# A change to a kernel

A Trainium2 kernel in Tile for eight cores. Each change is traced through the code before it is run; then its result is given, and at the end why.

## The inputs

From the reference program:

~~~python
kernel_name = 'mk_conv_seq_d1_conv_nchw256_86b073'
~~~

The reference program's inputs, by name, type and shape, before any split over the cores:

~~~text
x: bfloat16 [32, 256, 56, 56]
L0_conv_w1: bfloat16 [128, 128, 3, 3]
L0_conv_w2: bfloat16 [128, 128, 3, 3]
L0_conv_bn1_gamma: bfloat16 [128]
L0_conv_bn1_beta: bfloat16 [128]
L0_conv_bn1_mean: bfloat16 [128]
L0_conv_bn1_var: bfloat16 [128]
L0_conv_bn2_gamma: bfloat16 [128]
L0_conv_bn2_beta: bfloat16 [128]
L0_conv_bn2_mean: bfloat16 [128]
L0_conv_bn2_var: bfloat16 [128]
L0_conv_move0_bias: bfloat16 [128]
L0_conv_move1_bias: bfloat16 [128]
~~~

## The kernel

This version passes the check below.

~~~python
from concourse import mybir, bass
from concourse.libnrt import PhysicalAddress, logical_to_physical_core_id
from concourse.kernels.custom_comms.operand import get_peer_info
from concourse.masks import make_identity
BF = mybir.dt.bfloat16
F32 = mybir.dt.float32
OP = mybir.AluOpType
ACTF = mybir.ActivationFunctionType
EPS = 1e-5
NI = 4
HW = 56 * 56
CH = HW // 2
NCHUNK = 7 + 3 * NI
SLOTS = 4
ROWS = 7
G = 56 // ROWS
N = ROWS * 56
def input_shard_spec():
    return {}
def addr(arm, lg):
    return PhysicalAddress.from_phys(
        logical_to_physical_core_id(lg, arm.node_id_4), node_id=arm.node_id_4
    )
def kernel(tc, ins, outs):
    nc = tc.nc
    out = outs[0]
    x = ins["x"]
    ov = out.rearrange("(s k) (j f) h w -> k f j s (h w)", k=NI, f=4)
    pid = nc.sync.partition_id()
    root = pid == 0
    with (
        tc.sbuf_pool(name="const", bufs=1) as cst,
        tc.sbuf_pool(name="data", bufs=1) as dat,
        tc.sbuf_pool(name="work", bufs=3) as wk,
        tc.sbuf_pool(name="landp", bufs=SLOTS) as lp,
        tc.psum_pool(name="ps", bufs=5) as pp,
        tc.psum_pool(name="pss", bufs=1) as pss,
    ):
        A = [dat.tile([128, HW], BF, name=f"a{k}") for k in range(NI)]
        X2 = [[dat.tile([128, CH], BF, name=f"x2{k}{h}") for h in range(2)] for k in range(NI)]
        PU = [[dat.tile([128, CH], BF, name=f"pu{k}{h}") for h in range(2)] for k in range(NI // 2)]
        BA = [dat.tile([128, 58, 58], BF, name=f"ba{k}") for k in range(2)]
        BX = [dat.tile([128, 58, 58], BF, name=f"bx{k}") for k in range(2)]
        FA = dat.tile([128, HW], BF, name="fa")
        FX = dat.tile([128, CH], BF, name="fx")
        ident = cst.tile([128, 128], BF, name="ident")
        make_identity(nc, ident[:])
        prm = cst.tile([8, 128], BF, name="prm")
        prb = cst.tile([2, 128], BF, name="prb")
        pub = cst.tile([128, 2], BF, name="pub")
        w1r = cst.tile([128, 1152], BF, name="w1r")
        w2r = cst.tile([128, 1152], BF, name="w2r")
        xf = x.rearrange("b c h w -> b c (h w)")
        worker, feeder = pid != 0, pid == 1
        apid = nc.scalar.partition_id()
        aworker = apid != 0
        gfeeder = nc.gpsimd.partition_id() == 1
        def own(k, lo, hi, p=pid):
            return xf[bass.ds(p * NI + k, 1), lo:hi, :].rearrange("o c f -> (o c) f")
        def half(h):
            return slice(CH * h, CH * h + CH)
        def load_pu(i, h, b, q=nc.sync, p=pid, **kw):
            q.dma_start(
                out=PU[i][h][64 * b : 64 * b + 64, :], in_=own(2 * i + b, 192, 256, p)[:, half(h)], **kw
            )
        def load_x2(k, q=nc.sync, p=pid, **kw):
            for h in range(2):
                q.dma_start(out=X2[k][h][64:128, :], in_=own(k, 128, 192, p)[:, half(h)], **kw)
        def vec(n):
            return ins["L0_conv_" + n].rearrange("(o c) -> o c", o=1)
        bu0 = ins["L0_conv_move0_bias"].rearrange("(c o) -> c o", o=1)[64:128]
        bo1 = ins["L0_conv_move1_bias"].rearrange("(c t) -> c t", t=2)[:, 1:2]
        w2v = ins["L0_conv_w2"].rearrange("(j t) i h w -> t j (i h w)", t=2)
        def bias_pu(i, h):
            p = PU[i][h][:]
            nc.vector.tensor_scalar(p, p, pubf[:, 0:1], pubf[:, 1:2], OP.add, OP.add)
        def bias_x2(k, h):
            p = X2[k][h][64:128, :]
            nc.vector.tensor_scalar(p, p, b0x, None, OP.add)
        def border(t):
            nc.vector.memset(t[:, 0:1, :], 0.0)
            nc.vector.memset(t[:, 57:58, :], 0.0)
            nc.vector.memset(t[:, 1:57, 0:1], 0.0)
            nc.vector.memset(t[:, 1:57, 57:58], 0.0)
        pubf = cst.tile([128, 2], F32, name="pubf")
        def signs1():
            wb = cst.tile([128, 9, 128], BF, name="wb")
            i = w1r[:].rearrange("p (c k) -> p k c", k=9)
            nc.vector.tensor_scalar(wb[:], i, 0.0, 0.5, OP.is_ge, OP.subtract)
            return wb
        def signs2(wb, k):
            o = wb[:].rearrange("p k (t j) -> p k t j", t=2)
            i = w2r[:].rearrange("p (j t k) -> p k t j", t=2, k=9)
            nc.vector.tensor_scalar(o[:, k], i[:, k], 0.0, 0.5, OP.is_ge, OP.subtract)
        def turn(wb):
            pt = pss.tile([128, 2, 8, 128], BF, name="pt")
            ptf = pt[:].rearrange("p a b c -> p (a b) c")
            for k in range(9):
                nc.tensor.transpose(ptf[:, k], wb[:, k], ident[:])
            return ptf
        def copy_out(ptf, nm):
            wT = cst.tile([128, 9, 128], BF, name=f"wT{nm}")
            nc.vector.tensor_copy(wT[:, 0:5], ptf[:, 0:5])
            nc.scalar.copy(wT[:, 5:9], ptf[:, 5:9])
            return wT
        def binarize(dst, src, r0, r1):
            nc.vector.tensor_scalar(
                dst[:, 1 + r0 : 1 + r1, 1:57],
                src.rearrange("p (h w) -> p h w", w=56),
                0.0, 0.5, OP.is_ge, OP.subtract,
            )
        def binarize_a(k, h):
            binarize(BA[k % 2], A[k][:, half(h)], 28 * h, 28 * h + 28)
        b0x = b1e = s1 = c1 = s2 = c2 = hi1 = lo1 = w1T = w2T = None
        def conv(wT, src, g):
            ps = pp.tile([128, ROWS, 56], F32, name="ps")
            for k in range(9):
                dy, dx = divmod(k, 3)
                nc.tensor.matmul(
                    ps[:], lhsT=wT[:, k], rhs=src[:, ROWS * g + dy : ROWS * g + dy + ROWS, dx : dx + 56],
                    start=(k == 0), stop=(k == 8),
                )
            return ps
        gp = nc.gpsimd
        SYNC = mybir.DependencyInfo(mybir.DependencyClass.Sync, mybir.DependencyReason.DATA)
        def route(src, dst):
            i = get_peer_info(src, dst)
            return i.peer_pid, i.peer_routing_id, i.peer_dma_mask
        def arms():
            for arm in gp.switch_core_id(n=256):
                r = arm.logical % 8
                yield arm, r, [addr(arm, arm.logical - r + q) for q in range(8)]
        def signal(sem, local, arm, to, release):
            p, rid, mask = route(arm.pa, to)
            gp.remote_sem_update(sem, local, p, rid, mask & -mask, release=release)
        def transfer(dst, src, sem, local, arm, to):
            p, rid, mask = route(arm.pa, to)
            gp.remote_dma(dst, src, sem, local, p, rid, mask)
            return mask.bit_count()
        def top_up(sem, n):
            if n:
                gp.sem_inc(sem, n)
        slots = []
        told, outs_, now, issued, seen = (
            tc.alloc_semaphore(n) for n in ("told", "out", "now", "issued", "seen")
        )
        ends = {told: 0, outs_: 0}
        def credit():
            i = len(slots)
            land = lp.tile([128, 7, CH], BF, name="land")
            cr = tc.alloc_semaphore(f"credit{i}")
            slots.append((land, cr))
            ends[told] += 7
            with tc.tile_critical(name=f"credit{i}", done={(now, 1): [land[:]]}):
                gp.clobber_nop([gp.lower_ap(land[:])])
                gp.sem_inc(now, 1)
                for arm, r, peers in arms():
                    if r == 0:
                        for q in range(1, 8):
                            signal(cr, told, arm, peers[q], [land[:]])
                    else:
                        top_up(told, 7)
        stores = []
        def store(land, parts):
            done = []
            for dst, src in parts:
                d = nc.sync.dma_start(out=dst, in_=src, cond=root)
                if len(stores) >= 2:
                    for e in stores[-2]:
                        tc.add_manual_dep(d.ins, e.ins.name, SYNC)
                done.append(d)
            stores.append(done)
        sent = [0]
        def send(tile, pieces, parts, credits=0):
            i = sent[0]
            sent[0] += 1
            while len(slots) < credits:
                credit()
            if i == len(slots):
                slots.append((lp.tile([128, 7, CH], BF, name="land"), None))
            land, cr = slots[i]
            got = tc.alloc_semaphore(f"got{i}")
            out_ = outs_
            n = len(pieces)
            ends[out_] += 16 * n
            with tc.tile_critical(
                name=f"send{i}", done={(issued, 1): [land[:], tile[:]]}
            ):
                gp.clobber_nop([gp.lower_ap(land[:])])
                gp.keepalive_nop([gp.lower_ap(src) for _, _, src in pieces])
                for arm, r, peers in arms():
                    if r:
                        if cr is not None:
                            gp.wait_ge(cr, 1)
                        m = 0
                        for p0, p1, src in pieces:
                            w = src.shape[-1]
                            m += transfer(land[p0:p1, r - 1, 0:w], src, got, out_, arm, peers[0])
                        top_up(out_, 16 * n - m)
                        top_up(got, 80 * n)
                    else:
                        top_up(out_, 16 * n)
                gp.sem_inc(issued, 1)
            with tc.tile_critical(name=f"arrived{i}", done={(seen, 1): [land[:]]}):
                nc.sync.clobber_nop([nc.sync.lower_ap(land[:])])
                nc.sync.wait_ge(got, 80 * n)
                nc.sync.sem_inc(seen, 1)
            store(land, parts(land))
        fsem = {}
        def fed_parts(k):
            if k == 0:
                return [(PU[1][h][:], FA[:, half(h)]) for h in range(2)] + [(w2r[:], w2r[:])]
            parts = [(A[k][:], FA[:])]
            return parts + [(X2[k][h][64:128, :], FX[64 * h : 64 * h + 64, :]) for h in range(2)]
        def fed_tiles(k):
            if k == 0:
                return [PU[1][0][:], PU[1][1][:], w2r[:]]
            return [A[k][:], X2[k][0][:], X2[k][1][:]]
        def feed(k):
            got, out_, done = (tc.alloc_semaphore(f"f{n}{k}") for n in ("got", "out", "issued"))
            fsem[k] = got, out_
            parts = fed_parts(k)
            with tc.tile_critical(name=f"feed{k}", done={(done, 1): fed_tiles(k) + [FA[:], FX[:]][: 1 + (k > 0)]}):
                gp.clobber_nop([gp.lower_ap(d) for d, _ in parts])
                gp.keepalive_nop([gp.lower_ap(d) for _, d in parts])
                for arm, r, peers in arms():
                    if r == 1:
                        assert 48 == sum(transfer(d, f, got, out_, arm, peers[0]) for d, f in parts)
                    else:
                        top_up(out_, 48)
                    if r:
                        top_up(got, 48)
                gp.sem_inc(done, 1)
        def fed(k):
            met = tc.alloc_semaphore(f"fed{k}")
            with tc.tile_critical(name=f"fed{k}", done={(met, 1): fed_tiles(k)}):
                gp.clobber_nop([gp.lower_ap(d) for d, _ in fed_parts(k)])
                gp.wait_ge(fsem[k][0], 48)
                gp.sem_inc(met, 1)
        def stage(k):
            if k == 0:
                for h in range(2):
                    for b in range(2):
                        nc.sync.dma_start(
                            out=FA[64 * b : 64 * b + 64, half(h)], in_=xf[2 + b, 192:256, half(h)], cond=feeder
                        )
                return
            free = tc.alloc_semaphore(f"free{k}")
            with tc.tile_critical(name=f"free{k}", done={(free, 1): [FA[:], FX[:]]}):
                gp.clobber_nop([gp.lower_ap(t[:]) for t in (FA, FX)])
                gp.wait_ge(fsem[k - 1][1], 48)
                gp.sem_inc(free, 1)
            gp.dma_start(out=FA[:], in_=xf[k, 0:128, :], cond=gfeeder)
            for h in range(2):
                gp.dma_start(
                    out=FX[64 * h : 64 * h + 64, :], in_=xf[k, 128:192, half(h)], cond=gfeeder
                )
        def load(k):
            nc.sync.dma_start(out=A[k][:], in_=own(k, 0, 128), cond=worker)
            load_x2(k, cond=worker)
        def st(dst, src):
            nc.sync.dma_start(out=dst, in_=src, cond=root)
        def send_p(i, h, c0, c1_, credits=0):
            cs = slice(CH * h + c0, CH * h + c1_)
            def parts(land):
                return [
                    (ov[2 * i + b, 3][:, 1:, cs], land[64 * b : 64 * b + 64, :, 0 : c1_ - c0])
                    for b in range(2)
                ]
            send(PU[i][h], [(0, 128, PU[i][h][:, c0:c1_])], parts, credits)
        def own_p(i, h):
            for b in range(2):
                st(ov[2 * i + b, 3][:, 0, half(h)], PU[i][h][64 * b : 64 * b + 64, :])
        def send_q(k, credits):
            def parts(land):
                return [(ov[k, 1][:, 1:, half(h)], land[64 * h : 64 * h + 64]) for h in range(2)]
            a = A[k]
            send(a, [(64 * h, 64 * h + 64, a[64:128, half(h)]) for h in range(2)], parts, credits)
            st(ov[k, 1][:, 0, :], a[64:128, :])
        def send_r(k, h, credits):
            x2 = X2[k][h]
            def parts(land):
                return [(ov[k, 2 * q][:, 1:, half(h)], land[64 * q : 64 * q + 64]) for q in range(2)]
            send(x2, [(0, 128, x2[:])], parts, credits)
            for q in range(2):
                st(ov[k, 2 * q][:, 0, half(h)], x2[64 * q : 64 * q + 64, :])
        def evict(ps, s, c):
            t = wk.tile([128, N], F32, name="t")
            nc.scalar.activation(
                t[:], ps[:].rearrange("p h w -> p (h w)"), ACTF.Identity, bias=c[:], scale=s[:]
            )
            return t
        def conv1(k, hook=None, ready=()):
            a, bx = A[k], BX[k % 2]
            ready = list(ready)
            for g in range(G):
                cs = slice(N * g, N * g + N)
                x2 = X2[k][g // (G // 2)][:, N * (g % (G // 2)) : N * (g % (G // 2)) + N]
                t = evict(ready.pop(0) if ready else conv(w1T, BA[k % 2], g), s1, c1)
                nc.vector.tensor_tensor(a[:, cs], t[:], a[:, cs], OP.add)
                nc.vector.tensor_scalar(x2[0:64], a[0:64, cs], 1.0, -1.0, OP.min, OP.max)
                nc.vector.tensor_scalar(
                    a[64:128, cs], a[64:128, cs], hi1[64:128], lo1[64:128], OP.min, OP.max
                )
                binarize(bx, x2, ROWS * g, ROWS * g + ROWS)
                if hook:
                    hook(g)
        def conv2(k, credits, hook=None):
            bx = BX[k % 2]
            for g in range(G):
                x2 = X2[k][g // (G // 2)][:, N * (g % (G // 2)) : N * (g % (G // 2)) + N]
                t = evict(conv(w2T, bx, g), s2, c2)
                nc.vector.tensor_tensor(x2, t[:], x2, OP.add)
                nc.vector.tensor_scalar(x2, x2, 1.0, -1.0, OP.min, OP.max)
                if g == G // 2 - 1:
                    send_r(k, 0, credits[0])
                if hook:
                    hook(g)
            send_r(k, 1, credits[1])
        with tc.manual_schedule():
            nc.scalar.dma_start(
                out=w1r[:], in_=ins["L0_conv_w1"].rearrange("o i h w -> o (i h w)")
            )
            load_pu(0, 0, 0)
            load_pu(0, 0, 1, nc.scalar, apid)
            for h in range(2):
                nc.gpsimd.dma_start(out=pub[64 * h : 64 * h + 64, 0:1], in_=bu0)
                nc.gpsimd.dma_start(out=pub[64 * h : 64 * h + 64, 1:2], in_=bo1)
            for h in range(2):
                nc.sync.dma_start(out=A[0][:, half(h)], in_=own(0, 0, 128)[:, half(h)])
            for i, n in enumerate(["move0_bias", "move1_bias"]):
                nc.scalar.dma_start(out=prb[i : i + 1, :], in_=vec(n))
            def load_bn(m, base):
                for i, n in enumerate(["gamma", "beta", "mean", "var"]):
                    nc.gpsimd.dma_start(out=prm[base + i : base + i + 1, :], in_=vec(f"bn{m}_{n}"))
            load_bn(1, 0)
            load_pu(0, 1, 0)
            load_pu(0, 1, 1, nc.scalar, apid)
            border(BA[0])
            nc.vector.tensor_copy(pubf[:], pub[:])
            bias_pu(0, 0)
            wb1 = signs1()
            binarize_a(0, 0)
            w1T = copy_out(turn(wb1), "1")
            binarize_a(0, 1)
            load_x2(0, nc.scalar, apid)
            for t in range(2):
                nc.scalar.dma_start(out=w2r[64 * t : 64 * t + 64, :], in_=w2v[t], cond=aworker)
            own_p(0, 0)
            send_p(0, 0, 0, 392)
            for b in range(2):
                load_pu(1, 0, b, cond=worker)
            send_p(0, 0, 392, 784)
            load_bn(2, 4)
            bias_pu(0, 1)
            for b in range(2):
                load_pu(1, 1, b, cond=worker)
            send_p(0, 0, 784, CH)
            stage(0)
            load(1)
            own_p(0, 1)
            send_p(0, 1, 0, 784)
            load(2)
            feed(0)
            first = [conv(w1T, BA[0], g) for g in range(2)]
            pq = pss.tile([128, 6, 16], F32, name="pq")
            pr2 = prm[:].rearrange("r (j t) -> r t j", t=2)
            prb2 = prb[:].rearrange("r (j t) -> r t j", t=2)
            def columns(q, c0, rows, lo, hi):
                nc.tensor.matmul(
                    pq[0:64, q, c0 : c0 + rows], lhsT=lo, rhs=ident[0:rows, 0:rows], start=True, stop=True
                )
                nc.tensor.matmul(
                    pq[64:128, q, c0 : c0 + rows], lhsT=hi, rhs=ident[0:rows, 0:rows], start=True, stop=True
                )
            bl, bu, be, bo = prb[:, 0:64], prb[:, 64:128], prb2[:, 0], prb2[:, 1]
            for q, h in enumerate((bu, bo, bl, be)):
                columns(q, 0, 2, h, h)
            bv = cst.tile([128, 4, 2], F32, name="bv")
            nc.vector.tensor_copy(bv[:], pq[:, 0:4, 0:2])
            b0x, b1e = bv[64:128, 2, 0:1], bv[64:128, 3, 1:2]
            pq2 = pss.tile([128, 6, 16], F32, name="pq")
            pq = pq2
            columns(4, 0, 8, prm[:, 0:64], prm[:, 64:128])
            columns(5, 0, 8, pr2[:, 0], pr2[:, 1])
            pv = cst.tile([128, 2, 8], F32, name="pv")
            nc.vector.tensor_copy(pv[:], pq[:, 4:6, 0:8])
            sd = cst.tile([128, 2], F32, name="sd")
            for q in range(2):
                nc.vector.tensor_scalar(sd[:, q : q + 1], pv[:, q, 4 * q + 3 : 4 * q + 4], EPS, None, OP.add)
            nc.scalar.activation(sd[:], sd[:], ACTF.Sqrt)
            nc.vector.reciprocal(sd[:], sd[:])
            def bn_vectors(q, nm):
                inv = cst.tile([128, 1], F32, name=f"inv{nm}")
                s = cst.tile([128, 1], F32, name=f"s{nm}")
                c = cst.tile([128, 1], F32, name=f"c{nm}")
                gamma, beta, mean = (pv[:, q, 4 * q + i : 4 * q + i + 1] for i in range(3))
                nc.vector.tensor_tensor(inv[:], gamma, sd[:, q : q + 1], OP.mult)
                nc.vector.tensor_scalar(s[:], inv[:], 4.0, None, OP.mult)
                nc.vector.tensor_tensor(c[:], mean, inv[:], OP.mult)
                nc.vector.tensor_tensor(c[:], beta, c[:], OP.subtract)
                return s, c
            s1, c1 = bn_vectors(0, "1")
            s2, c2 = bn_vectors(1, "2")
            hi1 = cst.tile([128, 1], F32, name="hi1")
            lo1 = cst.tile([128, 1], F32, name="lo1")
            nc.vector.memset(hi1[0:64], 1.0)
            nc.vector.memset(lo1[0:64], -1.0)
            nc.vector.tensor_scalar(hi1[64:128], b1e, 1.0, None, OP.add)
            nc.vector.tensor_scalar(lo1[64:128], b1e, -1.0, None, OP.add)
            nc.vector.tensor_tensor(c1[64:128], c1[64:128], b1e, OP.add)
            border(BX[0])
            for h in range(2):
                bias_x2(0, h)
            send_p(0, 1, 784, CH, 5)
            load(3)
            fed(0)
            bias_pu(1, 0)
            send_p(1, 0, 0, CH, 6)
            own_p(1, 0)
            stage(1)
            wb2 = cst.tile([128, 9, 128], BF, name="wb2")
            turned = []
            def first_hook(g):
                if g == 5:
                    turned.append(copy_out(turn(wb2), "2"))
                if g == 1:
                    bias_pu(1, 1)
                    send_p(1, 1, 0, CH, 7)
                    own_p(1, 1)
                    feed(1)
                if g == 3:
                    border(BA[1])
                    border(BX[1])
                if g < 3:
                    for k in range(3 * g, 3 * g + 3):
                        signs2(wb2, k)
            def prepare(k):
                def hook(g):
                    if g in (2, 4):
                        binarize_a(k, g // 2 - 1)
                    if g in (5, 6):
                        bias_x2(k, g - 5)
                return hook
            conv1(0, first_hook, first)
            w2T = turned[0]
            send_q(0, 9)
            fed(1)
            stage(2)
            def second_hook(g):
                prepare(1)(g)
                if g == 5:
                    feed(2)
            conv2(0, (10, 11), second_hook)
            fed(2)
            stage(3)
            conv1(1, prepare(2))
            send_q(1, 12)
            feed(3)
            conv1(2)
            send_q(2, 13)
            fed(3)
            conv2(1, (14, 15), prepare(3))
            conv1(3)
            send_q(3, 17)
            conv2(2, (18, 19))
            conv2(3, (19, 19))
            fin = tc.alloc_semaphore("fin")
            with tc.tile_critical(name="fin", done={(fin, 1): [FA[:], FX[:]]}):
                gp.keepalive_nop([gp.lower_ap(FA[:]), gp.lower_ap(FX[:])])
                for sem, n in [*ends.items()] + [(fsem[k][1], 48) for k in fsem]:
                    gp.wait_ge(sem, n)
                gp.sem_inc(fin, 1)
~~~

## The check

Each version is built for the chip and then run in the instruction-level simulator with its race detector on. The run must end, and the outputs must be finite and agree with the reference within bounds. A version can fail by a data race, a semaphore race, a deadlock, NaN or inf, wrong values, a read of memory that it has not written, or a refusal by the build. The simulator fills memory that was never written with NaN and refuses most reads of bytes that still belong to an earlier tile. Tile gives a tile its slot at its first write; tiles of one tag take their slots in the order in which the code first writes them, while other ready work may be reordered; a deadlock over slots is found when the kernel is built.

## Change 1, to the kernel above

~~~diff
--- before.py
+++ after.py
@@ -53,8 +53,6 @@
         xf = x.rearrange("b c h w -> b c (h w)")
         worker, feeder = pid != 0, pid == 1
         apid = nc.scalar.partition_id()
-        aworker = apid != 0
-        gfeeder = nc.gpsimd.partition_id() == 1
         def own(k, lo, hi, p=pid):
             return xf[bass.ds(p * NI + k, 1), lo:hi, :].rearrange("o c f -> (o c) f")
         def half(h):
@@ -171,12 +169,12 @@
                 done.append(d)
             stores.append(done)
         sent = [0]
-        def send(tile, pieces, parts, credits=0):
+        def send(tile, pieces, parts):
             i = sent[0]
             sent[0] += 1
-            while len(slots) < credits:
+            while i and len(slots) < min(i + 2, NCHUNK):
                 credit()
-            if i == len(slots):
+            while i == 0 and len(slots) < SLOTS:
                 slots.append((lp.tile([128, 7, CH], BF, name="land"), None))
             land, cr = slots[i]
             got = tc.alloc_semaphore(f"got{i}")
@@ -207,25 +205,26 @@
                 nc.sync.sem_inc(seen, 1)
             store(land, parts(land))
         fsem = {}
+        def staged(k):
+            if k == 2:
+                return [A[3][:], X2[3][0][64:128, :], X2[3][1][64:128, :]]
+            return [FA[:], FX[0:64, :], FX[64:128, :]]
+        def stage_tiles(k):
+            return [A[3][:], X2[3][0][:], X2[3][1][:]] if k == 2 else [FA[:], FX[:]]
         def fed_parts(k):
-            if k == 0:
-                return [(PU[1][h][:], FA[:, half(h)]) for h in range(2)] + [(w2r[:], w2r[:])]
-            parts = [(A[k][:], FA[:])]
-            return parts + [(X2[k][h][64:128, :], FX[64 * h : 64 * h + 64, :]) for h in range(2)]
+            return [A[k][:], X2[k][0][64:128, :], X2[k][1][64:128, :]]
         def fed_tiles(k):
-            if k == 0:
-                return [PU[1][0][:], PU[1][1][:], w2r[:]]
             return [A[k][:], X2[k][0][:], X2[k][1][:]]
         def feed(k):
             got, out_, done = (tc.alloc_semaphore(f"f{n}{k}") for n in ("got", "out", "issued"))
             fsem[k] = got, out_
-            parts = fed_parts(k)
-            with tc.tile_critical(name=f"feed{k}", done={(done, 1): fed_tiles(k) + [FA[:], FX[:]][: 1 + (k > 0)]}):
-                gp.clobber_nop([gp.lower_ap(d) for d, _ in parts])
-                gp.keepalive_nop([gp.lower_ap(d) for _, d in parts])
+            dst, src = fed_parts(k), staged(k)
+            with tc.tile_critical(name=f"feed{k}", done={(done, 1): fed_tiles(k) + stage_tiles(k)}):
+                gp.clobber_nop([gp.lower_ap(d) for d in dst])
+                gp.keepalive_nop([gp.lower_ap(d) for d in src])
                 for arm, r, peers in arms():
                     if r == 1:
-                        assert 48 == sum(transfer(d, f, got, out_, arm, peers[0]) for d, f in parts)
+                        assert 48 == sum(transfer(d, f, got, out_, arm, peers[0]) for d, f in zip(dst, src))
                     else:
                         top_up(out_, 48)
                     if r:
@@ -234,54 +233,47 @@
         def fed(k):
             met = tc.alloc_semaphore(f"fed{k}")
             with tc.tile_critical(name=f"fed{k}", done={(met, 1): fed_tiles(k)}):
-                gp.clobber_nop([gp.lower_ap(d) for d, _ in fed_parts(k)])
+                gp.clobber_nop([gp.lower_ap(d) for d in fed_parts(k)])
                 gp.wait_ge(fsem[k][0], 48)
                 gp.sem_inc(met, 1)
+        def free(k):
+            left = tc.alloc_semaphore(f"free{k}")
+            with tc.tile_critical(name=f"free{k}", done={(left, 1): stage_tiles(k)}):
+                nc.sync.clobber_nop([nc.sync.lower_ap(t) for t in staged(k)])
+                nc.sync.wait_ge(fsem[k][1], 48)
+                nc.sync.sem_inc(left, 1)
         def stage(k):
-            if k == 0:
-                for h in range(2):
-                    for b in range(2):
-                        nc.sync.dma_start(
-                            out=FA[64 * b : 64 * b + 64, half(h)], in_=xf[2 + b, 192:256, half(h)], cond=feeder
-                        )
-                return
-            free = tc.alloc_semaphore(f"free{k}")
-            with tc.tile_critical(name=f"free{k}", done={(free, 1): [FA[:], FX[:]]}):
-                gp.clobber_nop([gp.lower_ap(t[:]) for t in (FA, FX)])
-                gp.wait_ge(fsem[k - 1][1], 48)
-                gp.sem_inc(free, 1)
-            gp.dma_start(out=FA[:], in_=xf[k, 0:128, :], cond=gfeeder)
-            for h in range(2):
-                gp.dma_start(
-                    out=FX[64 * h : 64 * h + 64, :], in_=xf[k, 128:192, half(h)], cond=gfeeder
-                )
+            a, lo, hi = staged(k)
+            nc.sync.dma_start(out=a, in_=xf[k, 0:128, :], cond=feeder)
+            for h, d in enumerate((lo, hi)):
+                nc.sync.dma_start(out=d, in_=xf[k, 128:192, half(h)], cond=feeder)
         def load(k):
             nc.sync.dma_start(out=A[k][:], in_=own(k, 0, 128), cond=worker)
             load_x2(k, cond=worker)
         def st(dst, src):
             nc.sync.dma_start(out=dst, in_=src, cond=root)
-        def send_p(i, h, c0, c1_, credits=0):
+        def send_p(i, h, c0, c1_):
             cs = slice(CH * h + c0, CH * h + c1_)
             def parts(land):
                 return [
                     (ov[2 * i + b, 3][:, 1:, cs], land[64 * b : 64 * b + 64, :, 0 : c1_ - c0])
                     for b in range(2)
                 ]
-            send(PU[i][h], [(0, 128, PU[i][h][:, c0:c1_])], parts, credits)
+            send(PU[i][h], [(0, 128, PU[i][h][:, c0:c1_])], parts)
         def own_p(i, h):
             for b in range(2):
                 st(ov[2 * i + b, 3][:, 0, half(h)], PU[i][h][64 * b : 64 * b + 64, :])
-        def send_q(k, credits):
+        def send_q(k):
             def parts(land):
                 return [(ov[k, 1][:, 1:, half(h)], land[64 * h : 64 * h + 64]) for h in range(2)]
             a = A[k]
-            send(a, [(64 * h, 64 * h + 64, a[64:128, half(h)]) for h in range(2)], parts, credits)
+            send(a, [(64 * h, 64 * h + 64, a[64:128, half(h)]) for h in range(2)], parts)
             st(ov[k, 1][:, 0, :], a[64:128, :])
-        def send_r(k, h, credits):
+        def send_r(k, h):
             x2 = X2[k][h]
             def parts(land):
                 return [(ov[k, 2 * q][:, 1:, half(h)], land[64 * q : 64 * q + 64]) for q in range(2)]
-            send(x2, [(0, 128, x2[:])], parts, credits)
+            send(x2, [(0, 128, x2[:])], parts)
             for q in range(2):
                 st(ov[k, 2 * q][:, 0, half(h)], x2[64 * q : 64 * q + 64, :])
         def evict(ps, s, c):
@@ -305,7 +297,7 @@
                 binarize(bx, x2, ROWS * g, ROWS * g + ROWS)
                 if hook:
                     hook(g)
-        def conv2(k, credits, hook=None):
+        def conv2(k, hook=None):
             bx = BX[k % 2]
             for g in range(G):
                 x2 = X2[k][g // (G // 2)][:, N * (g % (G // 2)) : N * (g % (G // 2)) + N]
@@ -313,10 +305,10 @@
                 nc.vector.tensor_tensor(x2, t[:], x2, OP.add)
                 nc.vector.tensor_scalar(x2, x2, 1.0, -1.0, OP.min, OP.max)
                 if g == G // 2 - 1:
-                    send_r(k, 0, credits[0])
+                    send_r(k, 0)
                 if hook:
                     hook(g)
-            send_r(k, 1, credits[1])
+            send_r(k, 1)
         with tc.manual_schedule():
             nc.scalar.dma_start(
                 out=w1r[:], in_=ins["L0_conv_w1"].rearrange("o i h w -> o (i h w)")
@@ -335,6 +327,9 @@
                     nc.gpsimd.dma_start(out=prm[base + i : base + i + 1, :], in_=vec(f"bn{m}_{n}"))
             load_bn(1, 0)
             load_pu(0, 1, 0)
+            for h in range(2):
+                for b in range(2):
+                    load_pu(1, h, b)
             load_pu(0, 1, 1, nc.scalar, apid)
             border(BA[0])
             nc.vector.tensor_copy(pubf[:], pub[:])
@@ -345,23 +340,17 @@
             binarize_a(0, 1)
             load_x2(0, nc.scalar, apid)
             for t in range(2):
-                nc.scalar.dma_start(out=w2r[64 * t : 64 * t + 64, :], in_=w2v[t], cond=aworker)
+                nc.scalar.dma_start(out=w2r[64 * t : 64 * t + 64, :], in_=w2v[t])
             own_p(0, 0)
             send_p(0, 0, 0, 392)
-            for b in range(2):
-                load_pu(1, 0, b, cond=worker)
             send_p(0, 0, 392, 784)
             load_bn(2, 4)
             bias_pu(0, 1)
-            for b in range(2):
-                load_pu(1, 1, b, cond=worker)
+            stage(1)
+            load(1)
             send_p(0, 0, 784, CH)
-            stage(0)
-            load(1)
             own_p(0, 1)
             send_p(0, 1, 0, 784)
-            load(2)
-            feed(0)
             first = [conv(w1T, BA[0], g) for g in range(2)]
             pq = pss.tile([128, 6, 16], F32, name="pq")
             pr2 = prm[:].rearrange("r (j t) -> r t j", t=2)
@@ -412,13 +401,13 @@
             border(BX[0])
             for h in range(2):
                 bias_x2(0, h)
-            send_p(0, 1, 784, CH, 5)
-            load(3)
-            fed(0)
+            feed(1)
+            send_p(0, 1, 784, CH)
+            load(2)
             bias_pu(1, 0)
-            send_p(1, 0, 0, CH, 6)
+            send_p(1, 0, 0, CH)
             own_p(1, 0)
-            stage(1)
+            stage(2)
             wb2 = cst.tile([128, 9, 128], BF, name="wb2")
             turned = []
             def first_hook(g):
@@ -426,9 +415,11 @@
                     turned.append(copy_out(turn(wb2), "2"))
                 if g == 1:
                     bias_pu(1, 1)
-                    send_p(1, 1, 0, CH, 7)
+                    send_p(1, 1, 0, CH)
                     own_p(1, 1)
-                    feed(1)
+                    fed(1)
+                    free(1)
+                    stage(3)
                 if g == 3:
                     border(BA[1])
                     border(BX[1])
@@ -444,27 +435,26 @@
                 return hook
             conv1(0, first_hook, first)
             w2T = turned[0]
-            send_q(0, 9)
-            fed(1)
-            stage(2)
+            send_q(0)
+            feed(2)
             def second_hook(g):
                 prepare(1)(g)
-                if g == 5:
-                    feed(2)
-            conv2(0, (10, 11), second_hook)
-            fed(2)
-            stage(3)
+                if g == 6:
+                    fed(2)
+            conv2(0, second_hook)
+            free(2)
+            load(3)
             conv1(1, prepare(2))
-            send_q(1, 12)
+            send_q(1)
             feed(3)
             conv1(2)
-            send_q(2, 13)
+            send_q(2)
             fed(3)
-            conv2(1, (14, 15), prepare(3))
+            conv2(1, prepare(3))
             conv1(3)
-            send_q(3, 17)
-            conv2(2, (18, 19))
-            conv2(3, (19, 19))
+            send_q(3)
+            conv2(2)
+            conv2(3)
             fin = tc.alloc_semaphore("fin")
             with tc.tile_critical(name="fin", done={(fin, 1): [FA[:], FX[:]]}):
                 gp.keepalive_nop([gp.lower_ap(FA[:]), gp.lower_ap(FX[:])])
~~~

### Trace

**Step 1. Hunks in order.**
- `aworker` and `gfeeder` removed (DMA conditions for `w2r` and for staging).
- `send` loses `credits`. Send 0 creates four `land` tiles (tag `land`, `bufs=SLOTS`=4), and later sends call `credit()` up to `min(i + 2, NCHUNK)`.
- `staged`/`stage_tiles` added. For k=2 the staging area is `A[3]` and the upper halves of `X2[3]`, otherwise `FA`/`FX`. `feed` now pairs the destinations of `fed_parts` with the sources of `staged` by `zip`. Semaphores `fgot{k}`, `fout{k}`.
- `free(k)` is a new function on the sync queue, waiting `fsem[k][1]` for 48. `stage` moves to sync.
- `send_p`, `send_q`, `send_r` and `conv2` lose the credit argument.
- `PU[1]` and `w2r` are loaded on every core. Feed 0 is gone.
- Calls of `stage`, `load`, `feed`, `fed` and `free` are moved.

**Step 2. Removed names.** Is `aworker` or `gfeeder` still read? `aworker` was read in the `w2r` load, which now has no `cond`. `gfeeder` was read in the old `stage`. Both uses are gone.

**Step 3. `PU[1]` and `w2r` on core 0.** Core 0 formerly received these by feed 0. Now `load_pu(1, h, b)` runs with `p=pid` and no `cond`, so core 0 loads its own images 2 and 3. `w2r` comes from `w2v[t]` on all cores. Both are written before `bias_pu(1, 0)` and `signs2`. Closed by those two load lines.

**Step 4. Feed 1.** On core 1, `stage(1)` fills `FA` from `xf[1, 0:128]` and `FX[0:64]`, `FX[64:128]` from the two halves. `feed(1)` sends three pieces, FA to `A[1]` and the FX halves to `X2[1][h][64:128]`. The shapes are 128×3136 and 64×1568 twice, and they match. `got` on core 0 reaches 48; other cores top up 48. Does core 0 have an earlier use of `A[1]`? Its `load(1)` has `cond=worker`, so it is not taken there, and no compute reads `A[1]` before `fed(1)`. Clean.

**Step 5. Feeds 2 and 3.** On core 1, `stage(2)` writes `A[3]`, and `feed(2)` reads it. Then `load(3)` overwrites it on the same core. The order is `feed(2)`, `fed(2)` at hook g=6, `free(2)`, `load(3)`. `free(2)` holds sync until `fout2` is 48, so the outgoing reads are finished. On core 0 `A[3]` is not touched by feed 2. `free(1)` precedes `stage(3)`, which reuses `FA`/`FX`, and feed 3 comes after that. `binarize_a(2)` runs in `conv1(1, prepare(2))`, after `fed(2)`; `binarize_a(3)` runs in `conv2(1, prepare(3))`, after `fed(3)`. `fin` also waits 48 on each `fout`, a second wait on a count that only grows. These accesses are ordered.

**Step 6. Slots of `land`, by hand.** `lp` has four slots, and a slot is given at first write. The first write of a land tile is `gp.clobber_nop([gp.lower_ap(land[:])])`, in `credit` or in `send`.
- i=0: the list grows to four tiles, all with `cr` None. Only land 0 is clobbered, and takes buffer 0.
- i=1: the bound is min(3, 19)=3, the length is 4, no credit. Land 1 takes buffer 1.
- i=2: the bound is 4, no credit. Land 2 takes buffer 2.
- i=3: the bound is 5 and the length is 4, so `credit()` runs first. It makes land 4 and clobbers it. Land 4 takes buffer 3, the last free one. Only then does send 3 clobber land 3, whose `cr` is None. All four buffers are taken, so land 3 must wait for the release of the oldest, land 0, and take buffer 0.

Does the passing code do this? There sends 0 to 3 had `credits=0`, so land 3 was created and first written in send 3, ahead of the credit of send 4 (`credits` 5). There land 3 had buffer 3, free from the beginning, and land 4 was the first reuse and carried a credit. The change exchanges the two.

**Step 7. What orders chunk 3's remote writes?** In `send`, a worker waits only `if cr is not None: gp.wait_ge(cr, 1)`. For i=3 `cr` is None. The worker's local clobber waits for its own land 0 to be released. On a worker `got0` is met by `top_up(got, 80 * n)`, and its store has `cond=root`, which is false there. So the worker's local release says nothing about core 0.

On core 0, buffer 0 is released when `arrived0` has seen 80 on `got0` (all seven workers) and both store DMAs have read land 0. No signal carries this to a worker before chunk 3. The `credit4` signal from core 0 is not waited on for send 3, and since land 4 took a fresh buffer it says nothing about land 0 either.

So worker 1's chunk 3 writes `land[0:128, 0, 0:784]` into core 0's buffer 0. Chunk 0 from worker 1 lies at `land[0:128, 0, 0:392]`, the same bytes. The store of chunk 0 on core 0 reads them by DMA, and nothing lies between.

**Step 8. Could some other order close it?** The issue order on the worker's gpsimd queue puts chunk 3 after chunks 0, 1 and 2, but this orders issue on the worker, not the read on core 0. The Trainium skill's DMA page states that nothing orders DMAs across the 16 engines and that the completion semaphore is the order a kernel author has. Here the relevant completion is that of core 0's store, and no worker waits on it. A slow worker 7 also delays `arrived0` while worker 1 is free to proceed. Data for chunk 3 depends only on `PU[0][1]` and `bias_pu(0, 1)`, both local and early. The suspicion stands: an unordered remote write against a read on core 0. Core 0's own clobber of land 3 is unordered with that arriving write as well.

**Step 9. Later trips.** i=4: the bound is 6, `credit()` makes land 5, which waits for the next release (land 1) and signals. Send 4 waits `credit4`. A middle trip, i=10: the bound is 12, so land 11 is credited before send 10, with its buffer's release behind it on core 0. i=18: the bound is 19, no more credits. From i=4 on every reuse is credited. Is there a cycle over slots? Land 3 needs store 0 and land 5 needs store 1; the chunks for both were issued by then. No stall, and the build should find none. `told` gets 7 per credit on each core, as counted in `ends`.

**Step 10. Weighing.** Staging through `A[3]` and the sync `free` are ordered. The fault is at i=3: an uncredited chunk has a reused buffer, because the credit of slot 4 is first written before slot 3. Overwritten data in the output, or a refused read, could follow on some timings, but the missing order exists on every schedule, and the race detector would meet it first. The forecast is a data race.

Verdict before the run: it fails with a data race (chance of passing: 14 in 100).

### Result

The version failed with a data race.

~~~text
concourse.bass_interp.WorkerRaceCondition: Worker process crashed during simulation: 1 (exit code 1)
Worker 1 raised bass_rust.RaceCondition: Multi-core race on land_204: prior op issued by core 1, current op issued by core 1 (detected on core 0)
WRITE(land_204) without proper synchronization with prior op WRITE(land_201) that updates got0 to 16, but this WRITE only waited on got0 >= 0.
Prior Instruction I-229 :  PL RemoteDMAHostgenTriggerAnt out=[dt.bfloat16@land_201_set:[[10976, 128], [1, 392]]] in=[dt.bfloat16@pu00_126_set:[[1568, 128], [1, 392]]] local_sem_update=SyncUpdate(sync_type='semaphore', id=102, ant_name='out', update_mode='sem-add-imm', update_value=16, update_reg=None) dma_engine_masks=[65535] alu_ops=[0] n_srcs=[1] n_dsts=[1] dst_core_ids=[4] dst_routing_ids=[0] dst_write_sems=[106] dst_write_sem_names=['got0'] src_core_ids=[256] src_read_sems=[256] src_read_sem_names=['']  layer=timed_kernel
Current Instruction I-3594 :  PL RemoteDMAHostgenTriggerAnt out=[dt.bfloat16@land_204_set:[[10976, 128], [1, 784]]] in=[dt.bfloat16@pu01_127_set:[[1568, 128], [1, 784]]] local_sem_update=SyncUpdate(sync_type='semaphore', id=102, ant_name='out', update_mode='sem-add-imm', update_value=16, update_reg=None) dma_engine_masks=[65535] alu_ops=[0] n_srcs=[1] n_dsts=[1] dst_core_ids=[4] dst_routing_ids=[0] dst_write_sems=[110] dst_write_sem_names=['got3'] src_core_ids=[256] src_read_sems=[256] src_read_sem_names=['']  layer=timed_kernel
Prior Instruction Traceback:
File "kernel.py", line 345, in kernel
send_p(0, 0, 0, 392)
File "kernel.py", line 262, in send_p
send(PU[i][h], [(0, 128, PU[i][h][:, c0:c1_])], parts)
File "kernel.py", line 196, in send
m += transfer(land[p0:p1, r - 1, 0:w], src, got, out_, arm, peers[0])
File "kernel.py", line 136, in transfer
gp.remote_dma(dst, src, sem, local, p, rid, mask)
~~~

## Trying a fix

Steps 6 and 7 found this fault. The message's `land_204` with `got3` is land 3 in send 3, and `land_201` with `got0` is land 0. Both writes come from core 1. A repair must let land 3 be first written before any credit; a guard of `SLOTS` does.

~~~diff
--- before.py
+++ after.py
@@ -173,5 +173,5 @@
             i = sent[0]
             sent[0] += 1
-            while i and len(slots) < min(i + 2, NCHUNK):
+            while i >= SLOTS and len(slots) < min(i + 2, NCHUNK):
                 credit()
             while i == 0 and len(slots) < SLOTS:
~~~

Lands 0 to 3 now take the four fresh buffers. Send 4 first makes credits 4 and 5, which need the releases of lands 0 and 1, both sent already. Later sends credit one ahead, and the total stays 15, so every reuse has a credit. The two credits before send 4 add no cycle. The remaining risk is a fault in the moved feeds, staging through `A[3]`, or `free` on sync that this race hid. Chance of passing: 82 in 100.

The patched version passed the check.

The pass confirms that the guard closes the race, and the moved feeds, `free` on sync and staging through `A[3]` held in the same run, which was not on a chip. The patch cures the fault: land 4, which has a credit, is now the first to reuse a slot. It gives up one early credit, since land 4's is now issued in send 4. A bound of `i + 1` up to send 3 would serve as well. The try's "must" is too strict: land 3 could also stay on the reused slot if core 0 sent a credit for it after the release of land 0 and each worker waited on that credit in send 3.

## Why change 1 failed

The rule that decides the case is the check's text, that a slot is given at first write, joined to the code's own protocol: a remote writer to a reused slot needs a credit. Before the change, land 3 was first written in send 3, ahead of any credit, so it had a fresh slot. No chip was run; by the code, chunk 3 could overwrite chunk 0 there before its store.

The trace in hindsight. Step 6 decided it: the credit at i=3 takes the fourth buffer and land 3 falls on buffer 0. Step 7 found the missing wait.

One clause of step 5 is false, without effect on the verdict: the wait in `fin` is a second wait only for feeds 1 and 2, whose counts `free(1)` and `free(2)` also wait on. `free(3)` is not called, so `fin` holds the only wait on the outgoing count of feed 3.

Step 7 set the write against core 0's store read, while the message reports write against write on the same bytes, under one missing order. The failing run also bears out step 9 on the build, since that version was built and reached the simulator. The patched version passed with the feeds and staging of steps 4 and 5 unchanged, so the race hid no second fault that the check finds. The refused read of step 10 was not seen.

To carry over. When slots are given at first write and only some tiles carry a credit for remote writers, list the first writes in code order after moving tile creation or credits, and check that for every tile landing on a reused slot something orders its remote writes after the release on the receiving core, as a credit that the writers wait on does.
